# Patch embedding, depthwise mixing, masked attention and quantised feed-forward over image pairs

A Trainium2 kernel in raw Bass, and a series of changes to it. Each change is traced through the code, then its result is given.

The kernel walks 16 pairs of images in software-pipelined turns of six slots; one turn holds the token mixer of pair `it`, the attention of pair `it - 1` and the feed-forward of older pairs. In the mixer, TensorE makes embedding chunks that ScalarE evacuates through Gelu into the padded grids `padA` and `padB`, and five depthwise layers follow, each with a pointwise product on TensorE or, for the last, a token-major one. VectorE runs nine taps of the first 128 channels with `pA` as its running sum and ends in `accA`. For the other 64 channels of both images, gpsimd makes tap products 0 to 3 and ScalarE products 4 to 8 in `prod`, and gpsimd adds them in four steps into `accB`. Beyond each engine's program order, order comes from counting semaphores, among them `emb_out` for the embedded grids, `dwA_tap` and `dwB_sum` for the depthwise results, `pw_full` for the pointwise outputs, and `mul_own` and `mul_act` for the products.

## The inputs

The reference program's inputs, by name, type and shape:

~~~text
x: float32 [32, 3, 224, 224]
txt: float32 [32, 128, 192]
L0_tok_pl_w: float32 [192, 3, 16, 16]
L0_tok_pl_b: float32 [192]
L0_tok_pl_dw: float32 [192, 1, 3, 3]
L0_tok_pl_pw: float32 [192, 192, 1, 1]
L0_tok_pl_pwb: float32 [192]
L0_tok_pg_w1: float32 [192, 768, 1, 1]
L0_tok_pg_b1: float32 [192]
L0_tok_pg_dw: float32 [192, 1, 3, 3]
L0_tok_pg_pw: float32 [192, 192, 1, 1]
L0_tok_pg_pwb: float32 [192]
L0_tok_pg_w2: float32 [192, 192, 1, 1]
L0_tok_pg_b2: float32 [192]
L0_tok_alpha: float32 [1, 192, 1, 1]
L0_tok_f1_dw: float32 [192, 1, 3, 3]
L0_tok_f1_pw: float32 [192, 192, 1, 1]
L0_tok_f1_pwb: float32 [192]
L0_tok_f2_dw: float32 [192, 1, 3, 3]
L0_tok_f2_pw: float32 [192, 192, 1, 1]
L0_tok_f2_pwb: float32 [192]
L0_tok_f3_dw: float32 [192, 1, 3, 3]
L0_tok_f3_pw: float32 [192, 192, 1, 1]
L0_tok_f3_pwb: float32 [192]
L0_tok_ln_g: float32 [192]
L0_tok_ln_b: float32 [192]
L0_tok_cls: float32 [1, 1, 192]
L0_attn_qw1: float32 [192, 192]
L0_attn_qb1: float32 [192]
L0_attn_qw2: float32 [192, 192]
L0_attn_qb2: float32 [192]
L0_attn_kw1: float32 [192, 192]
L0_attn_kb1: float32 [192]
L0_attn_kw2: float32 [192, 192]
L0_attn_kb2: float32 [192]
L0_attn_vw1: float32 [192, 192]
L0_attn_vb1: float32 [192]
L0_attn_vw2: float32 [192, 192]
L0_attn_vb2: float32 [192]
L0_attn_ln_w: float32 [192]
L0_attn_ln_b: float32 [192]
L0_ffn_w_in: float32 [1024, 192]
L0_ffn_g_in: float32 [192]
L0_ffn_w_out: float32 [192, 512]
L0_ffn_g_out: float32 [512]
~~~

## The kernel

This version passes the check below. Parts that the changes do not touch are left out, as marked.

~~~python
import concourse.bass as bass
from concourse import mybir
from contextlib import ExitStack
F32 = mybir.dt.float32
BF16 = mybir.dt.bfloat16
ALU = mybir.AluOpType
ACT = mybir.ActivationFunctionType
AXX = mybir.AxisListType.X
P = 128
D = 192
DB = D - P
IMAGES, SIDE, PATCH, CHANNELS = 32, 14, 16, 3
PAIRS = IMAGES // 2
N_PATCH = SIDE * SIDE
N_TXT = 128
T = 1 + N_PATCH + N_TXT
TILES = 3
ROWS = [P, P, T - 2 * P]
K_EMBED = CHANNELS * PATCH * PATCH
KC = K_EMBED // P
HID = 512
SPAN = 64
SEAM = P + SPAN - 1
LN_EPS, RMS_EPS, Q_EPS = 1e-5, 1e-6, 1e-5
MAGIC = 12582912.0
TAPS = 9
B_OWN = 4
B_SUMS = 4
PW_ = SIDE + 2
PAD_A = (2 * SIDE + 3) * PW_
PAD_B = PW_ * PW_
ROWS_A = 2 * SIDE + 1
IMG1 = (SIDE + 1) * SIDE
ACC_A = 1 + ROWS_A * SIDE
ACC_B = 1 + N_PATCH
VECTORS = ["pl_b", "pl_pwb", "pg_b1", "pg_pwb", "pg_b2", "alpha", "f1_pwb", "f2_pwb",
           "qb1", "kb1", "vb1", "qb2", "kb2"]
DWS = ["pg_dw", "pl_dw", "f1_dw", "f2_dw", "f3_dw"]
COLS = 2 * len(VECTORS) + 2 * TAPS * len(DWS)
BROADS = ["f3_pwb", "ln_g", "ln_b", "vb2", "attn_ln_w", "attn_ln_b", "g_in"]
SQUARES = ["pl_pw", "pg_pw", "pg_w2", "f1_pw", "f2_pw", "qw1", "kw1", "vw1", "qw2", "kw2"]
AA, B0A, B1A, AB0, AB1, BB = range(6)
U_XT, U_Q1, U_K1, U_V1, U_V2, U_Q2, U_K2, U_SC, U_Y = 0, 3, 6, 9, 12, 15, 18, 21, 23
UNITS = 26
EMB_GA, EMB_BB, EMB_LA = range(3)
EMBS = 3
G_, L_, F1_, F2_, F3_ = range(5)
PW_G, PW_W2, PW_L, PW_F1, PW_F2, PW_F3 = range(6)
PWS = 6
NT = 2 * TILES
F1_STEPS, S2_STEPS, WQ_STEPS, GATE_STEPS = 16, 6, 13, 8
SLOTS = 6
ENTRY = 4
def ffn_tile(s, lag):
    n = s - ENTRY - lag
    return (1, n + NT) if n < 0 else (0, n)
def first(pair):
    return isinstance(pair, int) and pair == 0
def build(nc, xt, txt, cls, squares, f3w, v2w, plw, w1w, haar, cols, broads, gout, win, wout, mask,
          ident, out):
    ctx = ExitStack()
    with ctx:
        def sb(name, shape, dt=F32):
            return ctx.enter_context(nc.sbuf_tensor(name, shape, dt))
        def sem(name):
            return ctx.enter_context(nc.semaphore(name))
# ... lines 67 to 78 left out
        w_in32 = sb("w_in32", [P, 2, 2 * HID])
        w_out32 = sb("w_out32", [P, 4, D])
        w_in = sb("w_in", [P, 2, 2 * HID], BF16)
        w_out = sb("w_out", [P, 4, D], BF16)
        c_mhalf = sb("c_mhalf", [P, NT])
        c_ones = sb("c_ones", [P, P])
        c_ws = sb("c_ws", [P, 10])
        x_sb = sb("x_sb", [P, KC, 2 * N_PATCH])
        padA = [sb(f"padA{i}", [P, PAD_A]) for i in range(3)]
        padB = [sb(f"padB{i}", [P, PAD_B]) for i in range(3)]
        accA = [sb(f"accA{i}", [P, ACC_A]) for i in range(2)]
        accB = [sb(f"accB{i}", [P, ACC_B]) for i in range(2)]
        prod = sb("prod", [P, TAPS, N_PATCH])
        locA, locB = sb("locA", [P, 2 * N_PATCH]), sb("locB", [P, N_PATCH])
        mixA, mixB = sb("mixA", [P, 2 * N_PATCH]), sb("mixB", [P, N_PATCH])
        g2A, g2B = sb("g2A", [P, 2 * N_PATCH]), sb("g2B", [P, N_PATCH])
        z_tok = sb("z_tok", [P, 2, 2, D])
        st_tok = sb("st_tok", [P, 4, 6])
        mv_tok = sb("mv_tok", [P, 4, 2])
        rs_tok, nm_tok = sb("rs_tok", [P, 4]), sb("nm_tok", [P, 4])
        h_sb = sb("h_sb", [P, NT, D])
        hb_sb = sb("hb_sb", [P, NT, D])
        xh = sb("xh", [P, TILES, 3 * P])
        xT = sb("xT", [P, 3, T])
        hq, hk, hv = sb("hq", [P, 3, T]), sb("hk", [P, 3, T]), sb("hv", [P, 3, T])
# ... lines 104 to 133 left out
        bank = [ctx.enter_context(nc.psum_tensor(f"bank{i}", [P, 512], F32)) for i in range(8)]
        pA, pB, pE = bank[0], bank[1], bank[2]
        pT = [bank[3], bank[4]]
        pUP, pGT, pF = bank[5], bank[6], bank[7]
        s_cst = sem("s_cst")
        s_zero = sem("s_zero")
        s_gate = sem("s_gate")
        s_abs = sem("s_abs")
        s_abs2 = sem("s_abs2")
        s_wq = sem("s_wq")
        s_fold = sem("s_fold")
        s_foldev = sem("s_foldev")
        x_loaded = sem("x_loaded")
        emb_full, emb_out = sem("emb_full"), sem("emb_out")
        dwA_tap = sem("dwA_tap")
        mul_own, mul_act = sem("mul_own"), sem("mul_act")
        dwB_sum = sem("dwB_sum")
        pw_full = sem("pw_full")
        g_act, glob_saved, loc_saved, f1_act = sem("g_act"), sem("glob_saved"), sem("loc_saved"), sem("f1_act")
        h_mixed, r_added = sem("h_mixed"), sem("r_added")
        z_step = sem("z_step")
        z_aff = sem("z_aff")
        tok_h, cls_put, txt_loaded = sem("tok_h"), sem("cls_put"), sem("txt_loaded")
        ln1 = sem("ln1")
        hb_done = sem("hb_done")
        stats_seen = sem("stats_seen")
        tap_seen = sem("tap_seen")
        x_normed, y_normed, z_normed = sem("x_normed"), sem("y_normed"), sem("z_normed")
        at_full = sem("at_full")
        at_act = sem("at_act")
        v_ready, sc_masked = sem("v_ready"), sem("sc_masked")
        a6 = sem("a6")
        y_scaled, h2_ready = sem("y_scaled"), sem("h2_ready")
        f1s = sem("f1s")
        f_tr1, f_xq, f_in, f_th, f_y = sem("f_tr1"), sem("f_xq"), sem("f_in"), sem("f_th"), sem("f_y")
        f_ss, f_yg, f_s2, f_tr2, f_yq = sem("f_ss"), sem("f_yg"), sem("f_s2"), sem("f_tr2"), sem("f_yq")
        f_o, f_out = sem("f_o"), sem("f_out")
        rs_z, rs_1, rs_o, rs_f, rr_f, rr_h = (sem(x) for x in ("rs_z", "rs_1", "rs_o", "rs_f", "rr_f", "rr_h"))
        f_e = sem("f_e")
        r1_ready, r2_ready = sem("r1_ready"), sem("r2_ready")
        stored = [sem("stored0"), sem("stored1")]
        def colA(name):
            i = 2 * VECTORS.index(name)
            return c_col[:, i:i + 1]
        def colB(name, lo=0, hi=P):
            i = 2 * VECTORS.index(name) + 1
            return c_col[lo:hi, i:i + 1]
        def tapcol(layer, part, k):
            i = 2 * len(VECTORS) + (2 * layer + part) * TAPS + k
            return c_col[:, i:i + 1]
        def row(name, n=P):
            return c_row[0:n, BROADS.index(name), :]
        def inner_A(t, img):
            lo = (1 + img * (SIDE + 1)) * PW_
            return t[:, lo:lo + SIDE * PW_].rearrange("p (r c) -> p r c", c=PW_)[:, :, 1:1 + SIDE]
        def inner_B(t, lo=0, hi=P):
            return t[lo:hi, PW_:PW_ + SIDE * PW_].rearrange("p (r c) -> p r c", c=PW_)[:, :, 1:1 + SIDE]
        def grid(ap):
            return ap.rearrange("p (r c) -> p r c", c=SIDE)
        def tap_view(t, rows, k):
            lo = (k // 3) * PW_
            return t[:, lo:lo + rows * PW_].rearrange("p (r c) -> p r c", c=PW_)[:, :, k % 3:k % 3 + SIDE]
        def img_cols(ap, img):
            return ap[:, img * N_PATCH:(img + 1) * N_PATCH]
        def wide(ap, n):
            return ap.unsqueeze(1).to_broadcast([ap.shape[0], n, D])
        def tok_cols(t):
            return slice(t * P, t * P + ROWS[t])
        CONSTS = [(w_sq[:], squares), (w_f3[:], f3w), (w_v2[:], v2w), (w_glob[:], w1w),
# ... lines 203 to 205 left out
        ALL_CONSTS = 16 * len(CONSTS)
        Y_UNITS = ((U_Y, ((0, 0), (0, 1))), (U_Y + 1, ((0, 2), (1, 2))), (U_Y + 2, ((1, 0), (1, 1))))
        CELLS = [(img, t, (P, ROWS[2])[t]) for img in range(2) for t in range(2)]
        FILL = [(t[:], 0.0) for t in (*padA, *padB, h_sb, y_sb, v_sb, sc2, mv_tok, mv_a, mv_y, mv_f, w_g)]
# ... lines 210 to 212 left out
        N_ZERO = len(FILL)
        def all_turns(eng, turn):
            turn(0, 0, True, False, False, False, True)
            turn(1, 1, True, True, False, False, True)
            turn(2, 0, True, True, True, False, True)
            with eng.Fori(3, PAIRS - 2, 2) as it:
                turn(it, 1, True, True, True, True, True)
                turn(it + 1, 0, True, True, True, True, True)
            turn(PAIRS - 1, 1, True, True, True, True, False)
            turn(PAIRS, 0, False, True, True, True, False)
            turn(PAIRS + 1, 1, False, False, True, True, False)
            turn(PAIRS + 2, 0, False, False, False, True, False)
        block = ctx.enter_context(nc.Block())
        @block.sync
        def _(sp):
            def load_x(pair):
                if not first(pair):
                    sp.wait_ge(emb_full, pair * EMBS)
                sp.dma_start(x_sb[:].rearrange("p k n -> p (k n)"), xt[pair]).then_inc(x_loaded, 16)
            def turn(it, par, tok, attn, ffn, ffnp, embed):
                for s in range(SLOTS):
# ... lines 234 to 262 left out
        def _(pe):
            mm = nc.tensor.matmul
            def square(i, chunks, dstA, dstB, n, after):
                w = w_sq[:, i]
                for img in range(2):
                    mm(dstA[img], w[:, AA, :], chunks[img], start=True, stop=False)
                    last = mm(dstA[img], w[:, B0A + img, :], chunks[2], start=False, stop=True)
                last.then_inc(after, 1)
                mm(dstB, w[:, AB0, :], chunks[0], start=True, stop=False)
                mm(dstB, w[:, AB1, :], chunks[1], start=False, stop=False)
                mm(dstB, w[:, BB, :], chunks[2], start=False, stop=True).then_inc(after, 1)
            def pointwise(i, srcA, srcB):
                square(i, [srcA[0], srcA[1], srcB], [img_cols(pA, 0), img_cols(pA, 1)], pB[:, 0:N_PATCH],
                       N_PATCH, pw_full)
            def acc_chunks(s):
                return ([accA[s][:, 1 + img * IMG1:1 + img * IMG1 + N_PATCH] for img in range(2)],
                        accB[s][:, 1:1 + N_PATCH])
            def embed_chunk(pair, m):
                if m == 0:
                    pe.wait_ge(x_loaded, pair * 16 + 16)
                if not (first(pair) and m == 0):
                    pe.wait_ge(emb_out, pair * EMBS + m)
                for k in range(KC):
                    last = mm(pE[:, 0:2 * N_PATCH], w_emb[:, k, m, :], x_sb[:, k, :], start=k == 0, stop=k == KC - 1)
                last.then_inc(emb_full, 1)
            def unit_free(a, u):
                if not (first(a) and u < 2):
                    pe.wait_ge(at_act, a * UNITS + u - 1)
            def took(a, u):
                pe.wait_ge(at_act, a * UNITS + u + 1)
# ... lines 293 to 304 left out
            def transposes(a):
                for t in range(TILES):
                    unit_free(a, U_XT + t)
                    pe.wait_ge(x_normed, a * TILES + t + 1)
                    n = ROWS[t]
                    for j, c in enumerate((0, 2, 1)):
                        last = nc.tensor.transpose(pT[(U_XT + t) % 2][:, c * P:c * P + n],
                                                   xh[0:n, t, j * P:(j + 1) * P], c_id[0:n, 0:n])
                    last.then_inc(at_full, 1)
# ... lines 314 to 353 left out
            def rounded_token_transposes(f, n):
                m = ROWS[n % TILES]
                if n == 0 and first(f):
                    pe.wait_ge(s_wq, WQ_STEPS)
                pe.wait_ge(r1_ready, f * NT + n + 1)
                if not (first(f) and n == 0):
                    pe.wait_ge(f_y, (f * NT + n) * 2)
                for c in range(2):
                    last = nc.tensor.transpose(pGT[:, c * P:c * P + m], r1[0:m, n, c * P:(c + 1) * P], c_id[0:m, 0:m])
                last.then_inc(f_tr1, 1)
            def ffn_in(f, n):
                m = ROWS[n % TILES]
                pe.wait_ge(f_xq, f * NT + n + 1)
                if not (first(f) and n < 2):
                    pe.wait_ge(f_yq, f * NT + n - 1)
                for half, dst in ((0, pUP), (1, pGT)):
                    for c in range(2):
                        last = mm(dst[0:m, :], xq[:, c, 0:m], w_in[:, c, half * HID:(half + 1) * HID],
                                  start=c == 0, stop=c == 1)
                last.then_inc(f_in, 1)
# ... lines 374 to 385 left out
            def ffn_out(f, n):
                m = ROWS[n % TILES]
                pe.wait_ge(f_yq, f * NT + n + 1)
                if not (first(f) and n == 0):
                    pe.wait_ge(f_out, f * NT + n)
                for c in range(4):
                    last = mm(pF[0:m, 0:D], yq[:, c, 0:m], w_out[:, c, :], start=c == 0, stop=c == 3)
                last.then_inc(f_o, 1)
            def last_layer(it):
                for img in range(2):
                    for t, m in ((0, P), (1, ROWS[2])):
                        lo = t * P
                        dst = (pA, pB)[img][0:m, t * D:(t + 1) * D]
                        mm(dst, accA[0][:, img * IMG1 + lo:img * IMG1 + lo + m], w_f3[:, 0, :], start=True, stop=False)
                        last = mm(dst, accB[0][:, lo:lo + m], w_f3[:, 1 + img, :], start=False, stop=True)
                    last.then_inc(pw_full, 1)
            def turn(it, par, tok, attn, ffn, ffnp, embed):
                a = it - 1
                sq = SQUARES.index
                for s in range(SLOTS):
# ... lines 406 to 419 left out
                    if attn and s == 3:
                        mlp(a, sq("kw2"), U_K2, hk)
                    if attn and s == 4:
                        scores(a)
                    if leaves:
                        ffn_out(it - 2 - bo, no)
                    if enters:
                        ffn_in(it - 2 - bi, ni)
                    if embed and s == 4:
                        embed_chunk(it + 1, EMB_BB)
                    if tok and s < 5:
                        pe.wait_ge(dwA_tap, (it * 5 + s + 1) * TAPS)
                        pe.wait_ge(dwB_sum, (it * 5 + s + 1) * B_SUMS)
                        cA, cB = acc_chunks(s % 2)
                    if tok and s == 0:
                        if not first(it):
                            pe.wait_ge(z_step, (it - 1) * 4 + 1)
                        pointwise(sq("pg_pw"), cA, cB)
                        pe.wait_ge(g_act, it + 1)
                        pointwise(sq("pg_w2"), [img_cols(g2A, 0), img_cols(g2A, 1)], g2B[:, :])
                    if attn and s == 0:
                        transposes(a)
                        took(a, U_XT + 2)
                        mlp(a, sq("qw1"), U_Q1, xT)
                    if tok and s == 1:
                        pe.wait_ge(glob_saved, it + 1)
                        pointwise(sq("pl_pw"), cA, cB)
                    if attn and s == 1:
# ... lines 448 to 473 left out
                    n += 1
            pe.wait_ge(s_foldev, KC)
            embed_chunk(0, EMB_GA)
            embed_chunk(0, EMB_BB)
            all_turns(pe, turn)
        @block.scalar
        def _(act):
            go = nc.scalar.activation
            def embed_out(pair, m):
                act.wait_ge(emb_full, pair * EMBS + m + 1)
                if m == EMB_BB:
                    if not first(pair):
                        act.wait_ge(dwB_sum, ((pair - 1) * 5 + L_ + 1) * B_SUMS)
                    for img in range(2):
                        o = slice(img * DB, (img + 1) * DB)
                        go(inner_B(padB[0], o.start, o.stop), grid(img_cols(pE, img)[DB:P]), ACT.Gelu,
                           bias=colB("pg_b1", DB, P))
                        last = go(inner_B(padB[1], o.start, o.stop), grid(img_cols(pE, img)[0:DB]), ACT.Gelu,
                                  bias=colB("pl_b", 0, DB))
                else:
                    layer, name = (G_, "pg_b1") if m == EMB_GA else (L_, "pl_b")
                    if not first(pair):
                        act.wait_ge(dwA_tap, ((pair - 1) * 5 + layer + 1) * TAPS)
                    for img in range(2):
                        last = go(inner_A(padA[layer], img), grid(img_cols(pE, img)), ACT.Gelu, bias=colA(name))
                last.then_inc(emb_out, 1)
            def took(a, u):
                act.wait_ge(at_full, a * UNITS + u + 1)
            def mlp_out(a, u0, dst, name, func):
                for c in range(3):
                    took(a, u0 + c)
                    go(dst[:, c, :], pT[(u0 + c) % 2][:, 0:T], func,
                       bias=colA(name) if c < 2 else colB(name)).then_inc(at_act, 1)
            def transposed(a):
                for t in range(TILES):
                    took(a, U_XT + t)
                    src = pT[(U_XT + t) % 2][:, 0:3 * P].rearrange("p (c n) -> p c n", c=3)
                    go(xT[:, :, tok_cols(t)], src[:, :, 0:ROWS[t]], ACT.Copy).then_inc(at_act, 1)
            def values_out(a):
                for t in range(TILES):
                    took(a, U_V2 + t)
                    m = ROWS[t]
                    src = pT[(U_V2 + t) % 2][0:m, 0:2 * D].rearrange("p (i d) -> p i d", i=2)
                    go(v_sb[0:m, t, :, :], src, ACT.Copy).then_inc(at_act, 1)
            def queries_out(a):
                for c in range(3):
                    took(a, U_Q2 + c)
                    src = pT[(U_Q2 + c) % 2]
                    if c < 2:
                        last = go(q2[:, c, :], src[:, 0:T], ACT.Identity, bias=colA("qb2"))
                    else:
                        go(q2[0:DB, 2, :], src[0:DB, 0:T], ACT.Identity, bias=colB("qb2", 0, DB))
                        last = go(q2[DB:P, 3, :], src[DB:P, 0:T], ACT.Identity, bias=colB("qb2", DB, P))
                    last.then_inc(at_act, 1)
            def scores_out(a):
                n1, n2 = P + ROWS[2], ROWS[2]
                for img in range(2):
                    took(a, U_SC + img)
                    src = pT[(U_SC + img) % 2]
                    go(sc0[:, img, 0:SEAM], src[:, 0:SEAM], ACT.Copy)
                    go(sc1[:, img, :], src[:, SEAM:SEAM + n1], ACT.Copy)
                    go(sc2[0:n2, img, :], src[0:n2, SEAM + n1:SEAM + n1 + n2], ACT.Copy).then_inc(at_act, 1)
            def mixed_values_out(a):
                if not first(a):
                    act.wait_ge(y_scaled, a)
                    act.wait_ge(h2_ready, a)
                for u, parts in Y_UNITS:
                    took(a, u)
                    n = ROWS[parts[0][1]]
                    src = pT[u % 2][0:n, 0:2 * D].rearrange("p (j d) -> p j d", j=2)
                    lo, hi = (img * TILES + t for img, t in parts)
                    go(y_sb[0:n, lo:hi + 1:hi - lo, :], src, ACT.Copy).then_inc(at_act, 1)
            def products(it, s):
                if s <= L_:
                    act.wait_ge(emb_out, it * EMBS + 2)
                elif s == F1_:
                    act.wait_ge(h_mixed, it + 1)
                elif s == F2_:
                    act.wait_ge(f1_act, it + 1)
                else:
                    act.wait_ge(r_added, it + 1)
                if not (first(it) and s == G_):
                    act.wait_ge(dwB_sum, (it * 5 + s) * B_SUMS)
                for k in range(B_OWN, TAPS):
                    last = go(grid(prod[:, k, :]), tap_view(padB[min(s, 2)], SIDE, k), ACT.Copy,
                              scale=tapcol(s, 1, k))
                last.then_inc(mul_act, 1)
            def input_norm(a):
                act.wait_ge(rs_1, a * 2 + 2)
                if not first(a):
                    act.wait_ge(at_full, (a - 1) * UNITS + U_XT + 3)
                for t in range(TILES):
                    m = ROWS[t]
                    for n, at, lo, hi in ((t, 0, 0, D), (TILES + t, 2 * P, 0, P), (TILES + t, D, P, D)):
                        last = go(xh[0:m, t, at:at + hi - lo], h_sb[0:m, n, lo:hi], ACT.Identity,
                                  bias=nm_a[0:m, n:n + 1], scale=rs_a[0:m, n:n + 1])
                    last.then_inc(x_normed, 1)
            def output_norm(a):
                act.wait_ge(rs_o, a * 2 + 2)
                for n in range(NT):
                    m = ROWS[n % TILES]
                    last = go(y_sb[0:m, n, :], y_sb[0:m, n, :], ACT.Identity,
                              bias=nm_y[0:m, n:n + 1], scale=rs_y[0:m, n:n + 1])
                last.then_inc(y_normed, 1)
            def token_norm(it):
                act.wait_ge(rs_z, it * 2 + 2)
                for img, t, m in CELLS:
                    c = t * 2 + img
                    last = go(z_tok[0:m, t, img, :], z_tok[0:m, t, img, :], ACT.Identity,
                              bias=nm_tok[0:m, c:c + 1], scale=rs_tok[0:m, c:c + 1])
                last.then_inc(z_normed, 1)
            def round_tokens(f, par):
                act.wait_ge(f1s, (f + 1) * F1_STEPS)
                if not first(f):
                    act.wait_ge(f_tr1, f * NT)
                for n in range(NT):
                    m = ROWS[n % TILES]
                    go(r1[0:m, n, 0:D], w_g[0:m, n, :], ACT.Copy, scale=sm[par][0:m, 8, n:n + 1],
                       bias=MAGIC).then_inc(r1_ready, 1)
            def round_hidden(f, n):
                m = ROWS[n % TILES]
                act.wait_ge(f_s2, (f * NT + n + 1) * S2_STEPS)
                go(r2[0:m, :], yg[0:m, :], ACT.Copy, scale=s2[0:m, 6:7], bias=MAGIC).then_inc(r2_ready, 1)
            def rounded_hidden(f, n):
                m = ROWS[n % TILES]
                act.wait_ge(f_tr2, f * NT + n + 1)
                if not (first(f) and n == 0):
                    act.wait_ge(f_o, f * NT + n)
                src = pUP[:, :].rearrange("p (c n) -> p c n", c=4)
                go(yq[:, :, 0:m], src[:, :, 0:m], ACT.Copy, bias=-MAGIC).then_inc(f_yq, 1)
            def rounded_tokens(f, n):
                m = ROWS[n % TILES]
                act.wait_ge(f_tr1, f * NT + n + 1)
                src = pGT[:, 0:2 * P].rearrange("p (c n) -> p c n", c=2)
                go(xq[:, :, 0:m], src[:, :, 0:m], ACT.Copy, bias=-MAGIC).then_inc(f_xq, 1)
            def gate_tanh(f, n, par):
                m = ROWS[n % TILES]
                act.wait_ge(f_in, f * NT + n + 1)
                go(th[0:m, :], pGT[0:m, :], ACT.Tanh, scale=sm[par][0:m, 9, n:n + 1]).then_inc(f_th, 1)
            def mean_square(f, n, par):
                m = ROWS[n % TILES]
                act.wait_ge(f_y, (f * NT + n + 1) * 2)
                go(sq_f[0:m, :], y_f[0:m, :], ACT.Square, accum_out=s2[0:m, 0:1]).then_inc(f_ss, 1)
                act.wait_ge(f_ss, f * NT + n + 1)
                go(s2[0:m, 1:2], s2[0:m, 0:1], ACT.Copy, scale=sm[par][0:m, 11, n:n + 1], bias=RMS_EPS).then_inc(f_e, 1)
            def glob_out(it):
                base = it * 2 * PWS
                act.wait_ge(pw_full, base + 2 * PW_G + 1)
                go(g2A[:, :], pA[:, 0:2 * N_PATCH], ACT.Gelu, bias=colA("pg_pwb"))
                act.wait_ge(pw_full, base + 2 * PW_G + 2)
                go(g2B[:, :], pB[:, 0:N_PATCH], ACT.Gelu, bias=colB("pg_pwb")).then_inc(g_act, 1)
            def mix_out(it):
                if first(it):
                    act.wait_ge(s_gate, GATE_STEPS)
                act.wait_ge(pw_full, it * 2 * PWS + 2 * PW_W2 + 2)
                go(mixA[:, :], pA[:, 0:2 * N_PATCH], ACT.Identity, bias=c_gate[:, 6:7], scale=c_gate[:, 2:3])
                go(mixB[:, :], pB[:, 0:N_PATCH], ACT.Identity, bias=c_gate[:, 7:8],
                   scale=c_gate[:, 3:4]).then_inc(glob_saved, 1)
            def loc_out(it):
                if not first(it):
                    act.wait_ge(r_added, it)
                act.wait_ge(pw_full, it * 2 * PWS + 2 * PW_L + 2)
                go(locA[:, :], pA[:, 0:2 * N_PATCH], ACT.Identity, bias=c_gate[:, 8:9])
                go(locB[:, :], pB[:, 0:N_PATCH], ACT.Identity, bias=c_gate[:, 9:10]).then_inc(loc_saved, 1)
            def f1_out(it):
                base = it * 2 * PWS
                act.wait_ge(pw_full, base + 2 * PW_F1 + 1)
                for img in range(2):
                    go(inner_A(padA[2], img), grid(img_cols(pA, img)), ACT.Relu, bias=colA("f1_pwb"))
                act.wait_ge(pw_full, base + 2 * PW_F1 + 2)
                go(inner_B(padB[2]), grid(pB[:, 0:N_PATCH]), ACT.Relu, bias=colB("f1_pwb")).then_inc(f1_act, 1)
            def turn(it, par, tok, attn, ffn, ffnp, embed):
                a = it - 1
# ... lines 647 to 708 left out
            for n in range(KC):
                act.wait_ge(s_fold, n + 1)
                go(w_emb[:, n, EMB_GA, :], bank[n % 2][:, 0:P], ACT.Copy)
                go(w_emb[:, n, EMB_BB, DB:P], bank[n % 2][:, P:D], ACT.Copy).then_inc(s_foldev, 1)
            embed_out(0, EMB_GA)
            embed_out(0, EMB_BB)
            all_turns(act, turn)
        @block.vector
        def _(dve):
            v = nc.vector
            def depthwise(it, s):
                base = it * 2 * PWS
                if s == G_:
                    dve.wait_ge(emb_out, it * EMBS + 1)
                    if not first(it):
                        dve.wait_ge(z_step, (it - 1) * 4 + 1)
                        dve.wait_ge(pw_full, base)
                elif s == L_:
                    dve.wait_ge(emb_out, it * EMBS + 3)
                    dve.wait_ge(glob_saved, it + 1)
                elif s == F1_:
                    dve.wait_ge(h_mixed, it + 1)
                elif s == F2_:
                    dve.wait_ge(f1_act, it + 1)
                else:
                    dve.wait_ge(r_added, it + 1)
                base = (it * 5 + s) * TAPS
                pad, acc = padA[min(s, 2)], accA[s % 2][:, 1:1 + ROWS_A * SIDE]
                run = pA[:, 0:ROWS_A * SIDE]
                for k in range(TAPS):
                    if k == 0:
                        v.tensor_scalar(grid(run), tap_view(pad, ROWS_A, k), tapcol(s, 0, k), None,
                                        ALU.mult).then_inc(dwA_tap, 1)
                    else:
                        dve.wait_ge(dwA_tap, base + k)
                        v.scalar_tensor_tensor(grid(acc if k == TAPS - 1 else run), tap_view(pad, ROWS_A, k),
                                               tapcol(s, 0, k), grid(run), ALU.mult, ALU.add).then_inc(dwA_tap, 1)
            def mix(it):
                dve.wait_ge(loc_saved, it + 1)
                for img in range(2):
                    v.scalar_tensor_tensor(inner_A(padA[2], img), grid(img_cols(pA, img)), c_gate[:, 4:5],
                                           grid(img_cols(mixA, img)), ALU.mult, ALU.add)
                v.scalar_tensor_tensor(inner_B(padB[2]), grid(pB[:, 0:N_PATCH]), c_gate[:, 5:6], grid(mixB[:, :]),
                                       ALU.mult, ALU.add).then_inc(h_mixed, 1)
            def add_loc(it):
                dve.wait_ge(pw_full, it * 2 * PWS + 2 * PW_F2 + 2)
                for img in range(2):
                    v.scalar_tensor_tensor(inner_A(padA[2], img), grid(img_cols(pA, img)), c_gate[:, 10:11],
                                           grid(img_cols(locA, img)), ALU.max, ALU.add)
                v.scalar_tensor_tensor(inner_B(padB[2]), grid(pB[:, 0:N_PATCH]), c_gate[:, 11:12], grid(locB[:, :]),
                                       ALU.max, ALU.add).then_inc(r_added, 1)
            def token_stats(it):
                if not first(it):
                    dve.wait_ge(tok_h, it * 2)
                for img, t, m in CELLS:
                    if t == 0:
                        dve.wait_ge(pw_full, it * 2 * PWS + 2 * PW_F3 + 1 + img)
                    last = v.tensor_tensor(z_tok[0:m, t, img, :], (pA, pB)[img][0:m, t * D:(t + 1) * D],
                                           row("f3_pwb", m), ALU.add)
# ... lines 768 to 778 left out
                v.tensor_scalar(nm_tok[:, :], mv_tok[:, :, 0], -1.0, None, ALU.mult)
                v.tensor_scalar(rs_tok[:, :], mv_tok[:, :, 1], LN_EPS, None, ALU.add).then_inc(z_step, 1)
            def input_stats(a):
                dve.wait_ge(tok_h, (a + 1) * 2)
# ... lines 783 to 795 left out
                v.tensor_scalar(nm_a[:, :], mv_a[:, :, 0], -1.0, None, ALU.mult)
                v.tensor_scalar(rs_a[:, :], mv_a[:, :, 1], LN_EPS, None, ALU.add).then_inc(ln1, 1)
            def output_stats(a):
                dve.wait_ge(at_act, (a + 1) * UNITS)
# ... lines 800 to 810 left out
                v.tensor_scalar(nm_y[:, :], mv_y[:, :, 0], -1.0, None, ALU.mult)
                v.tensor_scalar(rs_y[:, :], mv_y[:, :, 1], LN_EPS, None, ALU.add).then_inc(a6, 1)
            def token_scale_1(f, par):
                base = f * F1_STEPS
# ... lines 815 to 821 left out
                last.then_inc(f1s, 1)
                dve.wait_ge(f1s, base + 1)
                dve.sem_inc(stats_seen, 1)
                for n in range(NT):
                    m = ROWS[n % TILES]
                    last = v.bn_aggr(mv_f[0:m, n, :], st_f[0:m, n, :])
                last.then_inc(f1s, 1)
                dve.wait_ge(f1s, base + 2)
                v.tensor_scalar(rs, mv_f[:, :, 1], LN_EPS, None, ALU.add).then_inc(f1s, 1)
                for n in range(NT):
                    m = ROWS[n % TILES]
                    last = v.scalar_tensor_tensor(w_g[0:m, n, :], h2[par][0:m, n, :], mv_f[0:m, n, 0:1],
                                                  row("g_in", m), ALU.subtract, ALU.mult)
                last.then_inc(f1s, 1)
                dve.wait_ge(f1s, base + 4)
                v.tensor_reduce(mx, w_g[:, :, :], AXX, ALU.max, apply_absolute_value=True).then_inc(f1s, 1)
            def token_scale_2(f, par):
                base = f * F1_STEPS
                rs, t1, ms, rr = (sm[par][:, j, :] for j in range(4))
                dve.wait_ge(rs_f, f + 1)
                v.tensor_tensor(t1, mv_f[:, :, 1], rs, ALU.mult).then_inc(f1s, 1)
                dve.wait_ge(f1s, base + 6)
                v.tensor_tensor(ms, t1, rs, ALU.mult).then_inc(f1s, 1)
                dve.wait_ge(f1s, base + 7)
                v.tensor_scalar(rr, ms, RMS_EPS, None, ALU.add).then_inc(f1s, 1)
            def token_scale_3(f, par):
                rs, t1, ms, rr, c1, mx, mm_, inv, qs, hd, kk, ks = (sm[par][:, j, :] for j in range(12))
                count = [f * F1_STEPS + 8]
                def done(ins):
                    count[0] = count[0] + 1
                    ins.then_inc(f1s, 1)
                    dve.wait_ge(f1s, count[0])
# ... lines 854 to 862 left out
            def hidden_steps(leaving, rounding, entering):
# ... lines 864 to 872 left out
                if leaving:
# ... lines 874 to 878 left out
                    v.scalar_tensor_tensor(o_sb[no % 2][0:mo, :], pF[0:mo, 0:D], dq2[no % 2][0:mo, :],
                                           h2[po][0:mo, no, :], ALU.mult, ALU.add).then_inc(f_out, 1)
                if rounding:
                    dve.wait_ge(rr_h, f * NT + n + 1)
                    v.tensor_scalar(c2, e, sm[par][0:m, 10, n:n + 1], None, ALU.mult).then_inc(f_s2, 1)
                if entering:
                    fi, ni = entering
# ... lines 886 to 889 left out
                if rounding:
                    dve.wait_ge(f_s2, base + 2)
                    v.tensor_scalar(mm_, mx, c2, Q_EPS, ALU.mult, ALU.max).then_inc(f_s2, 1)
                    dve.wait_ge(f_s2, base + 3)
                    v.reciprocal(inv, mm_).then_inc(f_s2, 1)
                    v.tensor_scalar(dq2[n % 2][0:m, :], mm_, c_ws[0:m, 9:10], None, ALU.mult).then_inc(f_s2, 1)
                    dve.wait_ge(f_s2, base + 4)
                    v.tensor_scalar(qs, inv, 127.0, c2, ALU.mult, ALU.mult).then_inc(f_s2, 1)
                if entering:
# ... lines 899 to 927 left out
            def gdone(ins):
                gsteps[0] += 1
                ins.then_inc(s_gate, 1)
                dve.wait_ge(s_gate, gsteps[0])
# ... lines 932 to 942 left out
            def wdone(ins):
                steps[0] += 1
                ins.then_inc(s_wq, 1)
                dve.wait_ge(s_wq, steps[0])
# ... lines 947 to 953 left out
            for w32, w16, sc in ((w_in32, w_in, 6), (w_out32, w_out, 7)):
                wdone(v.tensor_scalar(w32[:], w32[:], c_ws[:, sc:sc + 1], MAGIC, ALU.mult, ALU.add))
                wdone(v.tensor_scalar(w32[:], w32[:], MAGIC, 1.0, ALU.subtract, ALU.min))
                wdone(v.tensor_scalar(w16[:], w32[:], -1.0, None, ALU.max))
            assert steps[0] == WQ_STEPS
            all_turns(dve, turn)
        @block.gpsimd
        def _(pool):
            g = nc.gpsimd
            def root(ap):
                m, n = ap.shape
                return g.tensor_tensor(ap, ap, c_mhalf[0:m, 0:n], ALU.pow)
            def hidden_scale(f, n):
                m = ROWS[n % TILES]
                pool.wait_ge(f_y, (f * NT + n + 1) * 2)
                if not (first(f) and n == 0):
                    pool.wait_ge(r2_ready, f * NT + n)
                g.tensor_tensor(yg[0:m, :], y_f[0:m, :], c_gout[0:m, :], ALU.mult).then_inc(f_yg, 1)
            def hidden_root(f, n):
                pool.wait_ge(f_e, f * NT + n + 1)
                root(s2[0:ROWS[n % TILES], 1:2]).then_inc(rr_h, 1)
            def depthwise(it, s):
                if s == G_:
                    pool.wait_ge(emb_out, it * EMBS + 2)
                    if not first(it):
                        pool.wait_ge(pw_full, it * 2 * PWS)
                elif s == L_:
                    pass
                elif s == F1_:
                    pool.wait_ge(h_mixed, it + 1)
                elif s == F2_:
                    pool.wait_ge(f1_act, it + 1)
                else:
                    pool.wait_ge(r_added, it + 1)
                layer = it * 5 + s
                if not (first(it) and s == G_):
                    pool.wait_ge(dwB_sum, layer * B_SUMS)
                pool.sem_inc(tap_seen, 1)
                for k in range(B_OWN):
                    g.tensor_scalar(grid(prod[:, k, :]), tap_view(padB[min(s, 2)], SIDE, k), tapcol(s, 1, k), None,
                                    ALU.mult).then_inc(mul_own, 1)
                pool.wait_ge(mul_own, (layer + 1) * B_OWN)
                pool.wait_ge(mul_act, layer + 1)
                g.tensor_tensor(prod[:, 0:4, :], prod[:, 0:4, :], prod[:, 4:8, :], ALU.add).then_inc(dwB_sum, 1)
                pool.wait_ge(dwB_sum, layer * B_SUMS + 1)
                g.tensor_tensor(prod[:, 0:2, :], prod[:, 0:2, :], prod[:, 2:4, :], ALU.add).then_inc(dwB_sum, 1)
                pool.wait_ge(dwB_sum, layer * B_SUMS + 2)
                g.tensor_tensor(prod[:, 0, :], prod[:, 0, :], prod[:, 1, :], ALU.add).then_inc(dwB_sum, 1)
                pool.wait_ge(dwB_sum, layer * B_SUMS + 3)
                g.tensor_tensor(accB[s % 2][:, 1:1 + N_PATCH], prod[:, 0, :], prod[:, 8, :],
                                ALU.add).then_inc(dwB_sum, 1)
            def center(rs, nm, at, after):
                root(rs[:, :]).then_inc(after, 1)
                pool.wait_ge(after, at)
                g.tensor_tensor(nm[:, :], nm[:, :], rs[:, :], ALU.mult).then_inc(after, 1)
            def turn(it, par, tok, attn, ffn, ffnp, embed):
                a, f = it - 1, it - 2
                for s in range(SLOTS):
                    (bq, nq), (bi, ni) = ffn_tile(s, 1), ffn_tile(s, 0)
                    if (ffn, ffnp)[bq]:
                        hidden_root(f - bq, nq)
                    if tok and s < 5:
                        depthwise(it, s)
                    if ffn and s == 0:
                        pool.wait_ge(a6, (f + 1) * 3)
                        center(rs_y, nm_y, f * 2 + 1, rs_o)
                    if attn and s == 0:
                        pool.wait_ge(ln1, (a + 1) * 3)
                        center(rs_a, nm_a, a * 2 + 1, rs_1)
                    if attn and s == 5:
                        pool.wait_ge(txt_loaded, (a + 1) * 64)
                        if ffn:
                            pool.wait_ge(h2_ready, f + 1)
                        g.tensor_tensor(hb_sb[:, :, :], h_sb[:, :, :], wide(row("attn_ln_b"), NT),
                                        ALU.add).then_inc(hb_done, 1)
                    if tok and s == 5:
                        pool.wait_ge(z_step, (it + 1) * 4)
# ... lines 1031 to 1043 left out
                    if ffn and s == 2:
# ... lines 1045 to 1047 left out
                        g.tensor_tensor(h2[par][:, :, :], y_sb[:, :, :], hb_sb[:, :, :],
                                        ALU.add).then_inc(h2_ready, 1)
                    if attn and s == 3:
                        pool.wait_ge(at_act, a * UNITS + U_V2 + TILES)
                        vv = v_sb[:].rearrange("p t i d -> p (t i) d")
                        g.tensor_tensor(vv, vv, wide(row("vb2"), NT), ALU.add).then_inc(v_ready, 1)
                    if attn and s == 4:
                        pool.wait_ge(at_act, a * UNITS + U_SC + 2)
# ... lines 1056 to 1058 left out
                    if tok and s == 5:
# ... lines 1060 to 1066 left out
                        for t, m in ((0, P), (1, ROWS[2])):
                            pool.wait_ge(z_aff, it * 2 + t + 1)
                            g.tensor_tensor(h_sb[0:m, t:t + TILES + 1:TILES, :], z_tok[0:m, t, :, :],
                                            wide(row("ln_b", m), 2), ALU.add).then_inc(tok_h, 1)
            for ap, value in FILL:
                g.memset(ap, value).then_inc(s_zero, 1)
            pool.wait_ge(s_cst, ALL_CONSTS)
            all_turns(pool, turn)
def kernel(**inputs):
# ... lines 1076 to 1082 left out
    def chunks(w):
        return np.ascontiguousarray(np.moveaxis(w.reshape((-1, P) + w.shape[1:]), 0, 1))
    def pair_blocks(w):
        o = np.zeros((P, 6, P), np.float32)
        o[:, AA] = w[:P, :P]
        o[:DB, B0A] = w[P:, :P]
        o[DB:, B1A] = w[P:, :P]
        o[:, AB0, :DB] = w[:P, P:]
        o[:, AB1, DB:] = w[:P, P:]
        o[:DB, BB, :DB] = w[P:, P:]
        o[DB:, BB, DB:] = w[P:, P:]
        return o
    def token_blocks(w):
        o = np.zeros((P, 3, D), np.float32)
        o[:, 0] = w[:P]
        o[:DB, 1] = w[P:]
        o[DB:, 2] = w[P:]
        return o
# ... lines 1101 to 1118 left out
    def put(i, j, val):
        cols[:, i:i + val.shape[1]] = val[:P]
        cols[:, j:j + val.shape[1]] = np.concatenate([val[P:], val[P:]])
# ... lines 1122 to 1142 left out
    for name, val in host.items():
        arrays[name] = np.ascontiguousarray(val)
        args[name] = nc.dram_tensor(name, arrays[name].shape, F32, kind="ExternalInput").ap()
    args["out"] = nc.dram_tensor("out", (IMAGES, T, D), F32, kind="ExternalOutput").ap()
# ... lines 1147 to 1150 left out
~~~

## The check

Each version is built for the chip and then run in the instruction-level simulator with its race detector on. The run must end, and the outputs must be finite and agree with the reference within bounds. A version can fail by a data race (a PSUM bank conflict among them), a semaphore race, a deadlock, NaN or inf, wrong values, a read of memory that it has not written, or a refusal by the build. The simulator fills memory that was never written with NaN and refuses most reads of bytes that still belong to an earlier tile.

## Change 1, to the kernel above

~~~diff
--- before.py
+++ after.py
@@ -25,7 +25,8 @@
 MAGIC = 12582912.0
 TAPS = 9
 B_OWN = 4
-B_SUMS = 4
+B_SUMS = 3
+B_INC = B_OWN + 1
 PW_ = SIDE + 2
 PAD_A = (2 * SIDE + 3) * PW_
 PAD_B = PW_ * PW_
~~~

This change lowers `B_SUMS` from four to three and defines a constant `B_INC`, leaving every wait and increment as written. Two things are to be checked: whether the `dwB_sum` thresholds built from `B_SUMS` match the increments that gpsimd's `depthwise` makes per layer, and whether TensorE's wait on `dwB_sum` holds its reads of `accB` until that layer's last sum has been written.

Gpsimd's `depthwise` attaches `.then_inc(dwB_sum, 1)` to four adds per layer: into `prod[:, 0:4, :]`, `prod[:, 0:2, :]`, `prod[:, 0, :]` and `accB[s % 2]`. With `B_SUMS` at three, the count that stands for a finished layer is 3(layer + 1), while the increments reach 4(layer + 1). Layer 0 is taken as finished at three of its four sums. The gap grows by one a layer, so layer 3's threshold of 12 is already reached by layers 0 to 2.

For pair 0, slot 0, TensorE's `pe.wait_ge(dwB_sum, (it * 5 + s + 1) * B_SUMS)` asks for 3. Gpsimd's `pool.wait_ge(dwB_sum, layer * B_SUMS + 3)` before the fourth add also asks for 3. One increment, that of the third sum, releases both.

Gpsimd then writes `accB[0][:, 1:1 + N_PATCH]` while `pointwise(sq("pg_pw"), cA, cB)` reads it as `chunks[2]`, up to the matmul with `w[:, BB, :]`. The `dwA_tap` wait covers only VectorE's taps. Nothing orders the read of `accB[0]` against the write, which is a data race.

Verdict: it fails with a data race.

Result: the version failed with a data race.

~~~text
RaceCondition: Single-core race (core 0)
WRITE(accB0) without proper synchronization with prior op READ(accB0) which is PE instruction #38, but this WRITE is only synchronized with PE instructions through #25.
Prior Instruction I-411 :  PE Matmult out=[dt.float32@bank1_set:[[512, 128], [1, 196]]] in=[dt.float32@accB0_set+1:[[197, 128], [1, 196]], dt.float32@w_sq_set+1408:[[7680, 128], [1, 128]]] start_tensor_calc=False stop_tensor_calc=True tile_size=(128, 128) tile_position=(0, 0)  update:S[pw_full]++1
Current Instruction I-6920 :  PL TensorTensor wait:S[dwB_sum]>=3 out=[dt.float32@accB0_set+1:[[197, 128], [1, 196]]] in=[dt.float32@prod_set:[[1764, 128], [1, 196]], dt.float32@prod_set+1568:[[1764, 128], [1, 196]]] op=AluOpType.add  update:S[dwB_sum]++1
~~~

## Change 2, to the kernel above

~~~diff
--- before.py
+++ after.py
@@ -719,7 +719,7 @@
             def depthwise(it, s):
                 base = it * 2 * PWS
                 if s == G_:
-                    dve.wait_ge(emb_out, it * EMBS + 1)
+                    dve.wait_ge(emb_out, it * EMBS + 2)
                     if not first(it):
                         dve.wait_ge(z_step, (it - 1) * 4 + 1)
                         dve.wait_ge(pw_full, base)
~~~

This change raises the `emb_out` count for which VectorE's `depthwise` waits at layer `G_` from the pair's first increment to its second. Two things are to be checked: whether `embed_out` for `EMB_BB` can make that second increment without needing the same pair's `G_` taps, and whether the new count still covers the writes of `padA[0]` that those taps read.

`embed_out` for `EMB_BB` takes `emb_out` to 3·it + 2. It waits for `emb_full` at 3·it + 2 and, past the first pair, for `dwB_sum` of the previous pair's layer `L_`. The pair's first chunk waits for `x_loaded`, and TensorE's chunk for `EMB_BB` waits for `emb_out` at 3·it + 1. It is issued before `all_turns` for pair 0, and otherwise in turn it − 1 at `s == 4`, above that slot's `dwA_tap` wait. None of these waits needs pair it's `G_` taps, which bring `dwA_tap` to 45·it + 9. Gpsimd's `depthwise` and ScalarE's `products` at `G_` already wait for 3·it + 2, so that layer depended on this count before. The wait closes no circle.

`padA[0]` is written by `embed_out` for `EMB_GA`, whose increment is number 3·it + 1. `embed_chunk` waits for `emb_out` at `pair * EMBS + m`, which fixes the order GA, BB, LA, so a count of 3·it + 2 contains GA's increment. The next pair's write of `padA[0]` still waits for `dwA_tap` at 45·it + 9. The taps read a complete grid that nobody overwrites.

Verdict: it passes the check.

Result: the version passed the check.

## Change 3, to the kernel above

~~~diff
--- before.py
+++ after.py
@@ -986,8 +986,6 @@
                 else:
                     pool.wait_ge(r_added, it + 1)
                 layer = it * 5 + s
-                if not (first(it) and s == G_):
-                    pool.wait_ge(dwB_sum, layer * B_SUMS)
                 pool.sem_inc(tap_seen, 1)
                 for k in range(B_OWN):
                     g.tensor_scalar(grid(prod[:, k, :]), tap_view(padB[min(s, 2)], SIDE, k), tapcol(s, 1, k), None,
~~~

This change removes gpsimd's wait on `dwB_sum` at the head of `depthwise`, before its own tap products. Two things are to be checked: whether the writes of `prod[:, 0:4, :]` stay ordered after the previous layer's sums that read those slices, and whether the `mul_act` wait still orders the new sums after the previous layer's last `dwB_sum` increment.

The fourth sum of layer 0 reads `prod[:, 0, :]` and `prod[:, 8, :]` and writes `accB[0]`. Before issuing it gpsimd waited for `dwB_sum` at 3, so its first three sums are known to be complete and the fourth is not. In layer 1 the `L_` branch is `pass`, and `pool.sem_inc(tap_seen, 1)` waits for nothing. The next instruction is the tap product for `k` = 0, which writes `prod[:, 0, :]`.

That write therefore has no order after the fourth sum's read of the same slice: a data race on `prod`. Slices 1 to 3 were last read by the first three sums and are safe. The Trainium skill's GPSIMD page says a core starts the next instruction once it finishes its share of the last; both instructions are elementwise over the same partitions, so by that page each core finishes its share of the sum before it overwrites the slice. The check's detector still counts it.

The second place holds. ScalarE's `products` waits for `dwB_sum` at `(it * 5 + s) * B_SUMS` before it increments `mul_act`, so layer 1's sums follow layer 0's fourth increment. Gpsimd's `mul_act` wait stands after the tap products, too late for them.

Verdict: it fails with a data race.

Result: the version failed with a data race.

~~~text
RaceCondition: Single-core race (core 0)
WRITE(prod) without proper synchronization with prior op READ(prod) which is Pool instruction #37, but this WRITE is only synchronized with Pool instructions through #36.
Prior Instruction I-6920 :  PL TensorTensor wait:S[dwB_sum]>=3 out=[dt.float32@accB0_set+1:[[197, 128], [1, 196]]] in=[dt.float32@prod_set:[[1764, 128], [1, 196]], dt.float32@prod_set+1568:[[1764, 128], [1, 196]]] op=AluOpType.add  update:S[dwB_sum]++1
[cut]
~~~
